# A change to a kernel

A Trainium2 kernel in raw Bass. Each change is traced through the code before it is run; then its result is given, and at the end why.

## The inputs

From the reference program:

~~~python
kernel_name = 'mk_xattn_ffn_d1_seqx_r8_2118c0'
~~~

The reference program's inputs, by name, type and shape:

~~~text
x: float32 [32, 64, 256]
ctx_512: float32 [32, 64, 64]
L0_ffn_router_w: float32 [64, 256]
L0_ffn_gate_up_proj: float32 [64, 128, 256]
L0_ffn_down_proj: float32 [64, 256, 64]
L0_ffn_shared_gate_w: float32 [64, 256]
L0_ffn_shared_up_w: float32 [64, 256]
L0_ffn_shared_down_w: float32 [256, 64]
L0_ffn_shared_expert_gate_w: float32 [1, 256]
~~~

## The kernel

This version passes the check below. Parts that the changes do not touch are left out, as marked.

~~~python
from contextlib import ExitStack
import concourse.bass as bass
from concourse import mybir
F32 = mybir.dt.float32
F32R = mybir.dt.float32r
BF16 = mybir.dt.bfloat16
I32 = mybir.dt.int32
U32 = mybir.dt.uint32
ALU = mybir.AluOpType
ACT = mybir.ActivationFunctionType
AX = mybir.AxisListType.X
P = 128
B, S, C = 32, 64, 256
KS, KD = 64, 64
KV, G, D = 8, 4, 8
T = B * S // P
CH = C // P
E, I, TOPK = 64, 64, 8
N = B * S
EPS = 1e-5
SCALE = float(D) ** -0.5
CAP = P + N
ROW = C + 2 * TOPK
FS = 3 * I + 1
TILES = -(-((N * TOPK + E * (P - 1)) // P) // 4) * 4
BIG = float(1 << 20)
WCH = 4
class Steps:
    def __init__(self, sem, *names):
        self.sem, self.names = sem, names
    def mark(self, ins, name):
        assert name in self.names
        return ins.then_inc(self.sem, 1)
# ... lines 34 to 39 stand in the diff
        for u in range(unroll):
            step(i * unroll + u if u else i * unroll, u)
    for s in range(rounds, rounds + lag):
        step(s, s % unroll)
def hold(eng, passed):
    eng.sem_inc(passed, 1)
def live(s, lag, rounds):
    return not isinstance(s, int) or 0 <= s - lag < rounds
def later(s, n):
    return not isinstance(s, int) or s >= n
RSQRT = ["v", "guess"] + [f"n{i}{c}" for i in range(3) for c in "abc"]
# ... lines 51 to 60 left out
def at(i):
    return bass.ds(i, 1)
def moe_block(nc, x, ctx_, router_w, gate_up, down, sh_gate, sh_up, sh_down, sh_weight, out):
# ... lines 64 to 67 left out
    with ExitStack() as ctx:
        def sb(name, shape, dt=F32):
            return ctx.enter_context(nc.sbuf_tensor(name, shape, dt))
        keep = dict(
            w_gu=sb("w_gu", [P, E, CH, P]),
            w_dn=sb("w_dn", [I, E, C]),
            acc=sb("acc", [P, T, C]),
            w_fs=sb("w_fs", [P, CH, FS]),
            w_sd=sb("w_sd", [I, C]),
            mean=sb("mean", [P, T, 2]),
            rstd=sb("rstd", [P, T]),
            ident=sb("ident", [P, P]),
            kvmask=sb("kvmask", [P, KV]),
            pick=sb("pick", [64, 32, 64], F32R),
            before=sb("before", [P, P], BF16),
            ones=sb("ones", [P, P], BF16),
            iota_e=sb("iota_e", [P, E]),
# ... lines 85 to 90 stand in the diff
        route(nc, keep, lists, ctx_)
        experts(nc, keep, lists, results)
        combine(nc, keep, results, out_tiles)
def prepare(nc, k, lists, x_tiles, router_w, gate_up, down, sh_gate, sh_up, sh_down, sh_weight):
    w_gu, w_dn, acc, w_fs, w_sd = k["w_gu"], k["w_dn"], k["acc"], k["w_fs"], k["w_sd"]
    mean, rstd, ident, kvmask, pick = k["mean"], k["rstd"], k["ident"], k["kvmask"], k["pick"]
    before, ones, iota_e, list_base, dest = k["before"], k["ones"], k["iota_e"], k["list_base"], k["dest"]
    chunks = E // WCH
    with ExitStack() as ctx:
        def sb(name, shape, dt=F32):
            return ctx.enter_context(nc.sbuf_tensor(f"prepare_{name}", shape, dt))
        def sem(name):
            return ctx.enter_context(nc.semaphore(f"prepare_{name}"))
# ... lines 104 to 108 left out
        stats = sb("stats", [P, T, 6])
        sel32 = sb("sel32", [64, 32])
        rs_tmp = sb("rs_tmp", [P, 3, T])
        ps_gu = [ctx.enter_context(nc.psum_tensor(f"prepare_ps_gu{u}", [P, 2, CH, P], F32)) for u in range(2)]
        ps_dn = [ctx.enter_context(nc.psum_tensor(f"prepare_ps_dn{u}", [I, 2, C], F32)) for u in range(2)]
        ps_fs = ctx.enter_context(nc.psum_tensor("prepare_ps_fs", [P, 2, FS], F32))
        ps_sd = ctx.enter_context(nc.psum_tensor("prepare_ps_sd", [I, C], F32))
# ... lines 116 to 119 left out
        passed = sem("passed")
# ... lines 121 to 124 left out
        dve_rs = Steps(sem("dve_rs"), *RSQRT)
# ... lines 126 to 140 left out
            def step(s, u):
                if later(s, 2):
                    pe_chunk.wait(sp, s - 2, "dn1")
                    hold(sp, passed)
                sp.dma_start(gu_in[u][:, :, :], gu_dram[at(s)].rearrange("n f e c -> (n f) e c")
                             ).then_inc(gu_loaded[u], 16)
                for h in range(CH):
                    sp.dma_start(dn_in[u][:, h, :, :],
                                 dn_dram[at(s), h].rearrange("n p e i -> (n p) e i")).then_inc(gu_loaded[u], 16)
# ... lines 150 to 160 left out
            def step(s, u):
                for h in range(2):
                    pe_chunk.wait(act, s, f"gu{h}")
                    act_chunk.mark(nc.scalar.copy(w_gu[:, bass.ds(s * WCH + 2 * h, 2), :, :], ps_gu[h][:, :, :, :]),
                                   f"gu{h}")
# ... lines 166 to 203 left out
            def step(s, u):
                for h in range(2):
                    pe_chunk.wait(dve, s, f"dn{h}")
                    dve_chunk.mark(dve.tensor_copy(w_dn[:, bass.ds(s * WCH + 2 * h, 2), :], ps_dn[h][:, :, :]),
                                   f"dn{h}")
# ... lines 209 to 219 left out
        def _(pool):
# ... lines 221 to 234 left out
            pool.memset(filler[:, C:C + TOPK], -1.0).then_inc(filler_made, 2)
# ... lines 236 to 246 left out
            pool.iota(iota_e[:, :], [[1, E]], base=0, channel_multiplier=0, allow_small_or_imprecise_dtypes=True)
            pool.iota(list_base[:, :], [[CAP, E]], base=P, channel_multiplier=0, allow_small_or_imprecise_dtypes=True)
            pool.iota(dest[:, :, :], [[P * TOPK, T], [1, TOPK]], base=-int(BIG), channel_multiplier=TOPK,
                      allow_small_or_imprecise_dtypes=True)
            pool.memset(k["chosen"][:, 0, :], 0.0)
def route(nc, k, lists, ctx_):
# ... lines 253 to 258 stand in the diff
        def sem(name):
            return ctx.enter_context(nc.semaphore(f"route_{name}"))
        def psum(name, shape):
            return ctx.enter_context(nc.psum_tensor(f"route_{name}", shape, F32))
# ... lines 263 to 268 stand in the diff
        q_hi = [sb(f"q_hi{u}", [P, 2, G, S], F32R) for u in range(2)]
        q_lo = [sb(f"q_lo{u}", [P, 2, G, S], F32R) for u in range(2)]
        negmax = sb("negmax", [P, 2, 4, KV])
        negmax_t = sb("negmax_t", [64, P], F32R)
        probs = [sb(f"probs{b}", [P, 4, G * S]) for b in range(2)]
        rden = sb("rden", [P, 4, KV])
# ... lines 275 to 289 stand in the diff
        silu = sb("silu", [P, I])
        hid = sb("hid", [P, I])
        hid_t = sb("hid_t", [I, P])
        top_e = sb("top_e", [P, TOPK])
# ... lines 294 to 305 stand in the diff
        ps_qb = ps_q[:, :, :].rearrange("p g (b s) -> p b g s", b=2)
        ps_s = [psum(f"ps_s{u}", [P, KV, KS]) for u in range(2)]
        ps_t = psum("ps_t", [P, 4, G * S])
        ps_v = psum("ps_v", [P, 512])
# ... lines 310 to 321 stand in the diff
        shift_made = sem("shift_made")
# ... lines 323 to 349 stand in the diff
        @block.sync
# ... lines 351 to 357 stand in the diff
                sp.dma_start(key_in[u][:, :], ctx_keys[at(s)].rearrange("n p d -> (n p) d")).then_inc(kv_loaded[u], 16)
                for c in range(2):
                    sp.dma_start(val_in[u][c * KS:(c + 1) * KS, :, :],
                                 ctx_vals[at(s)].rearrange("n t b d -> (n t) b d")).then_inc(kv_loaded[u], 16)
# ... lines 362 to 379 stand in the diff
                for c in range(2):
                    rows = slice(c * KS, (c + 1) * KS)
# ... lines 382 to 562 stand in the diff
                for b in range(2):
                    for g in range(2):
                        rows = slice(g * S, (g + 1) * S)
                        o = attn[b * S:(b + 1) * S, :].rearrange("p (v h g d) -> p h v g d", h=2, g=2, d=D)[:, :, :, g, :]
                        r = rden[rows, 2 * b:2 * b + 2, :].rearrange("p h (v o) -> p h v o", o=1)
# ... lines 568 to 640 stand in the diff
                x_t = acc[:, at(s), :].rearrange("p o c -> p (o c)")
# ... lines 642 to 666 stand in the diff
                pool.memset(vals[u][:, :, :, :], 0.0).then_inc(zeroed, 1)
            pool.wait_ge(zeroed, 2)
            for u in range(2):
# ... lines 670 to 684 stand in the diff
def experts(nc, k, lists, results):
    w_gu, w_dn, ident, ones, chosen = k["w_gu"], k["w_dn"], k["ident"], k["ones"], k["chosen"]
    with ExitStack() as ctx:
        def sb(name, shape, dt=F32):
            return ctx.enter_context(nc.sbuf_tensor(f"experts_{name}", shape, dt))
        def sem(name):
            return ctx.enter_context(nc.semaphore(f"experts_{name}"))
        def psum(name, shape):
            return ctx.enter_context(nc.psum_tensor(f"experts_{name}", shape, F32))
        U = 4
        rows = [sb(f"rows{u}", [P, ROW]) for u in range(U)]
        rows_t = [sb(f"rows_t{u}", [P, CH, P]) for u in range(2)]
        silu = [sb(f"silu{u}", [P, I]) for u in range(2)]
        hid = [sb(f"hid{u}", [P, I]) for u in range(2)]
        hid_t = [sb(f"hid_t{u}", [I, P]) for u in range(2)]
        made = [sb(f"made{u}", [P, C]) for u in range(U)]
        junk = sb("junk", [P, U, TOPK])
        goes_f = sb("goes_f", [P, U])
        goes = [sb(f"goes{u}", [P, 1], I32) for u in range(U)]
        ps_t = [psum(f"ps_t{u}", [P, CH, P]) for u in range(2)]
        ps_gu = [psum(f"ps_gu{u}", [P, 2 * I]) for u in range(2)]
        ps_h = [psum(f"ps_h{u}", [I, P]) for u in range(2)]
# ... lines 707 to 725 left out
        where = sb("where", [E, 1])
        where2 = sb("where2", [E, 1])
        where_r = sb("where_r", [E, P])
        trow = sb("trow", [1, TILES])
        passed = sem("passed")
        const = sem("const")
# ... lines 732 to 738 stand in the diff
        act_t = Steps(sem("act_t"), "t")
        pe_gu = Steps(sem("pe_gu"), "gu")
        act_s = Steps(sem("act_s"), "silu")
        dve_h = Steps(sem("dve_h"), "hid")
        pe_h = Steps(sem("pe_h"), "h")
        dve_t = Steps(sem("dve_t"), "h")
        pe_o = Steps(sem("pe_o"), "o")
        act_o = Steps(sem("act_o"), "o")
        dve_to = Steps(sem("dve_to"), "sum", "goes")
        block = ctx.enter_context(nc.Block())
        LAG = 3
# ... lines 750 to 762 left out
            def step(s, u):
                dve_to.wait(pool, s, "goes")
                act_o.wait(pool, s, "o")
                hold(pool, passed)
                pool.indirect_dma_start(
                    out=results, out_offset=bass.IndirectOffsetOnAxis(ap=goes[u][:, 0:1], axis=0),
                    in_=made[u][:, :], in_offset=None, bounds_check=N * TOPK - 1, oob_is_err=False
                ).then_inc(stored[u], 16)
# ... lines 771 to 776 left out
            def step(s, u):
                if later(s, U):
                    pe_t.wait(sp, s - U, "t")
                    hold(sp, passed)
                    dve_to.wait(sp, s - U, "sum")
                    hold(sp, passed)
                r = sp.value_load(tile_row[0:1, at(s)], min_val=0, max_val=E * CAP - P)
                sp.dma_start(rows[u][:, :], lists[bass.ds(r, P), :]).then_inc(loaded[u], 16)
# ... lines 785 to 854 left out
        def _(dve):
            def mk(ins, name):
                dve_tab.mark(ins, name)
                dve_tab.wait(dve, 0, name)
# ... lines 859 to 870 left out
            mk(dve.tensor_tensor(where[:, :], list_start[:, :], cnt[:, :], ALU.add), "where")
            mk(dve.scalar_tensor_tensor(out=where2[:, :], in0=begins[:, :], scalar=float(P), in1=where[:, :],
                                        op0=ALU.mult, op1=ALU.add), "where2")
            mk(dve.tensor_scalar(where_r[:, :], onesf[:, :], where2[:, 0:1], None, ALU.mult), "where_r")
            pe_tab.wait(dve, 0, "expert")
            mk(dve.tensor_copy(tile_exp_f[:, :], ps_o[1][:, 0:TILES]), "exp_f")
            mk(dve.tensor_copy(tile_exp[:, :], tile_exp_f[0:1, :]), "exp")
            mk(dve.tensor_tensor(trow[:, :], ps_o[0][0:1, 0:TILES], iota_j128[:, :], ALU.subtract), "trow")
            mk(dve.tensor_scalar(tile_row[:, :], trow[:, :], 0.0, None, ALU.max), "row")
            def step(s, u):
                if live(s, 0, TILES):
# ... lines 882 to 886 left out
                    dve_to.wait(dve, s, "sum")
# ... lines 888 to 890 left out
                if live(s, 1, TILES):
                    b = (u - 1) % 2
                    act_s.wait(dve, s - 1, "silu")
                    if later(s, 3):
                        pe_h.wait(dve, s - 3, "h")
                    dve_h.mark(dve.tensor_tensor(hid[b][:, :], silu[b][:, :], ps_gu[b][:, I:2 * I], ALU.mult), "hid")
                if live(s, 2, TILES):
                    b = u % 2
                    pe_h.wait(dve, s - 2, "h")
# ... lines 900 to 905 stand in the diff
    with ExitStack() as ctx:
        def sem(name):
            return ctx.enter_context(nc.semaphore(f"combine_{name}"))
        U = 2
        got = [ctx.enter_context(nc.sbuf_tensor(f"got{u}", [P, TOPK, C], F32)) for u in range(U)]
        loaded = [sem(f"loaded{u}") for u in range(U)]
        passed = sem("passed")
        summed = Steps(sem("summed"), *[f"k{j}" for j in range(TOPK)])
# ... lines 914 to 917 left out
        def _(sp):
            def step(s, u):
                if later(s, U):
                    summed.wait(sp, s - U, f"k{TOPK - 1}")
                    hold(sp, passed)
                sp.dma_start(got[u][:, :, :], by_tile[at(s)].rearrange("n p k c -> (n p) k c")).then_inc(loaded[u], 16)
# ... lines 924 to 938 left out
            def step(s, u):
                summed.wait(act, s, f"k{TOPK - 1}")
                hold(act, passed)
                act.dma_start(out_tiles[:, at(s), :], acc[:, at(s), :]).then_inc(stored, 16)
# ... lines 943 to 960 left out
~~~

## The check

Each version is built for the chip and then run in the instruction-level simulator with its race detector on. The run must end, and the outputs must be finite and agree with the reference within bounds. A version can fail by a data race, a semaphore race, a deadlock, NaN or inf, wrong values, a read of memory that it has not written, or a refusal by the build. The simulator fills memory that was never written with NaN and refuses most reads of bytes that still belong to an earlier tile.

## Change 1, to the kernel above

~~~diff
--- before.py
+++ after.py
@@ -34,6 +34,7 @@
     def wait(self, eng, rnd, name):
         eng.wait_ge(self.sem, rnd * len(self.names) + (self.names.index(name) + 1))
 def pipelined(eng, step, rounds, lag, unroll, first):
+    assert first % unroll == 0 and (rounds - first) % unroll == 0
     for s in range(first):
         step(s, s % unroll)
     with eng.Fori(first // unroll, rounds // unroll) as i:
@@ -85,6 +86,7 @@
             list_base=sb("list_base", [P, E]),
             dest=sb("dest", [P, T, TOPK]),
             weights=sb("weights", [P, T, TOPK]),
+            esum=sb("esum", [P, T]),
             chosen=sb("chosen", [P, 2, E], BF16),
         )
         prepare(nc, keep, lists, x_tiles, router_w, gate_up, down, sh_gate, sh_up, sh_down, sh_weight)
@@ -253,6 +255,7 @@
     acc, w_fs, w_sd, mean, rstd, ident = k["acc"], k["w_fs"], k["w_sd"], k["mean"], k["rstd"], k["ident"]
     kvmask, pick, before, ones = k["kvmask"], k["pick"], k["before"], k["ones"]
     iota_e, list_base, dest, weights, chosen = k["iota_e"], k["list_base"], k["dest"], k["weights"], k["chosen"]
+    esum = k["esum"]
     with ExitStack() as ctx:
         def sb(name, shape, dt=F32):
             return ctx.enter_context(nc.sbuf_tensor(f"route_{name}", shape, dt))
@@ -263,6 +266,7 @@
         key_in = [sb(f"key_in{u}", [P, KD]) for u in range(2)]
         val_in = [sb(f"val_in{u}", [P, 2, KD]) for u in range(2)]
         key_hl = sb("key_hl", [P, 2, KD], F32R)
+        key_t = [sb(f"key_t{u}", [P, P]) for u in range(2)]
         keys = [sb(f"keys{u}", [P, 2, KV, KS], F32R) for u in range(2)]
         vals = [sb(f"vals{u}", [P, 2, KV, D + 1]) for u in range(2)]
         q_tok = sb("q_tok", [P, G, 2, KD])
@@ -275,15 +279,15 @@
         attn = sb("attn", [P, C])
         st = sb("st", [P, 6])
         mv = sb("mv", [P, 2])
+        ln_v = sb("ln_v", [P, 1])
         rs2 = sb("rs2", [P, 1])
-        rs_tmp = sb("rs_tmp", [P, 3])
+        shift2 = sb("shift2", [P, 1])
+        eps = sb("eps", [P, 1])
         row = [sb(f"row{u}", [P, ROW]) for u in range(2)]
         h_t = sb("h_t", [P, CH, P])
         lg = sb("lg", [P, FS])
-        top = sb("top", [P, TOPK])
         nlmax = sb("nlmax", [P, 1])
         ex = sb("ex", [P, E])
-        esum = sb("esum", [P, 1])
         eg = sb("eg", [P, I + 1])
         den = sb("den", [P, I + 1])
         sig = sb("sig", [P, I + 1])
@@ -294,12 +298,8 @@
         idx = sb("idx", [P, TOPK], U32)
         marked = sb("marked", [P, E])
         picked = sb("picked", [P, E], BF16)
-        rsum = sb("rsum", [P, 1])
-        top_p = sb("top_p", [P, TOPK])
-        psumk = sb("psumk", [P, 1])
-        rpk = sb("rpk", [P, 1])
         slot = sb("slot", [P, E])
-        junk = sb("junk", [P, TOPK, E])
+        placed = sb("placed", [P, E])
         posf = sb("posf", [P, TOPK])
         pos = [sb(f"pos{u}", [P, TOPK], I32) for u in range(2)]
         ps_q = psum("ps_q", [P, G, P])
@@ -310,12 +310,12 @@
         ps_h = psum("ps_h", [P, 512])
         ps_l = psum("ps_l", [P, 512])
         ps_pv = ps_v[:, 0:4 * KV * (D + 1)].rearrange("p (a v d) -> p a v d", a=4, v=KV)
-        ps_rank = ps_v[:, 288:288 + E]
-        ps_max = ps_v[0:64, 352:352 + P]
-        ps_key = ps_h[:, 0:P]
-        ps_ht = ps_h[:, P:P + C].rearrange("p (c t) -> p c t", c=CH)
-        ps_hid = ps_h[0:I, 384:384 + P]
+        ps_max = ps_v[0:64, 384:384 + P]
+        ps_key = ps_h[:, 384:384 + P]
+        ps_ht = ps_h[:, 0:C].rearrange("p (c t) -> p c t", c=CH)
+        ps_hid = ps_h[0:I, C:C + P]
         ps_lg = ps_l[:, 0:FS]
+        ps_rank = ps_l[:, 0:E]
         ps_sh = ps_l[:, 256:256 + C]
         shift = sb("shift", [P, T])
         passed = sem("passed")
@@ -323,27 +323,30 @@
         zeroed = sem("zeroed")
         kv_loaded = [sem(f"kv_loaded{u}") for u in range(2)]
         scattered = [sem(f"scattered{u}") for u in range(2)]
-        act_q = Steps(sem("act_q"), "tokens", "high")
-        dve_q = Steps(sem("dve_q"), "key_high", "key_low", "low", "keys")
+        act_l = Steps(sem("act_l"), "tokens")
+        dve_l = Steps(sem("dve_l"), "high", "low")
+        pe_q = Steps(sem("pe_q"), "key", "q")
+        act_q = Steps(sem("act_q"), "key", "high")
+        dve_q = Steps(sem("dve_q"), "low", "keys")
         act_v = Steps(sem("act_v"), "vals")
-        pe_q = Steps(sem("pe_q"), "key", "q")
         pe_s = Steps(sem("pe_s"), "s0", "s1", "s2", "s3")
-        dve_s = Steps(sem("dve_s"), "s0", "s1", "s2", "s3", "copy", "high", "low")
+        dve_s = Steps(sem("dve_s"), "s0", "s1", "s2", "s3", "copy")
         pe_m = Steps(sem("pe_m"), "max")
+        dve_m = Steps(sem("dve_m"), "high", "low")
         pe_t = Steps(sem("pe_t"), "t0", "t1")
         act_t = Steps(sem("act_t"), "t0a", "t0b", "t1a", "t1b")
         pe_v = Steps(sem("pe_v"), "v0", "v1")
-        dve_v = Steps(sem("dve_v"), "recip", "attn", "sum", "stats", "mean", "row")
-        dve_rs = Steps(sem("dve_rs"), *RSQRT)
+        dve_v = Steps(sem("dve_v"), "recip", "attn", "sum", "stats", "mean")
+        act_n = Steps(sem("act_n"), "ln", "rstd", "row")
+        dve_n = Steps(sem("dve_n"), "shift")
         pe_h = Steps(sem("pe_h"), "h_t", "logits")
-        act_h = Steps(sem("act_h"), "h_t", "logits", "gates", "gate", "exp")
-        dve_g = Steps(sem("dve_g"), "den", "sig", "silu", "hid", "top", "nlmax")
-        dve_r = Steps(sem("dve_r"), "top_e", "index", "idx", "dest", "marked", "picked", "chosen", "rsum", "p",
-                      "psum", "rpk", "w")
+        act_h = Steps(sem("act_h"), "h_t", "logits", "e_gates", "e_weight", "ln", "sig", "exp")
+        dve_g = Steps(sem("dve_g"), "nlmax", "silu", "hid")
+        dve_r = Steps(sem("dve_r"), "top_e", "marked", "index", "picked", "weights", "idx", "dest", "chosen")
         pe_hid = Steps(sem("pe_hid"), "hid", "rank", "shared")
         act_hid = Steps(sem("act_hid"), "hid")
         dve_sh = Steps(sem("dve_sh"), "shared")
-        dve_p = Steps(sem("dve_p"), "slot", "posf", "pos")
+        dve_p = Steps(sem("dve_p"), "slot", "placed", "posf", "pos")
         block = ctx.enter_context(nc.Block())
         ctx_keys = ctx_.rearrange("(n b) t d -> n (b t) d", b=2)
         ctx_vals = ctx_.rearrange("(n b) t d -> n t b d", b=2)
@@ -351,7 +354,7 @@
         def _(sp):
             def step(s, u):
                 if later(s, 2):
-                    dve_q.wait(sp, s - 2, "key_low")
+                    dve_l.wait(sp, s - 2, "low")
                     hold(sp, passed)
                     act_v.wait(sp, s - 2, "vals")
                     hold(sp, passed)
@@ -362,18 +365,70 @@
             pipelined(sp, step, T, 0, 2, 2)
         def kv_wait(eng, s, u):
             eng.wait_ge(kv_loaded[u], (s - u) * 24 + 48)
+        LAG = 6
         @block.scalar
         def _(act):
-            act.wait_ge(shift_made, 1)
+            act.preload_act_table_set("natural_log_exp_and_others")
+            act.wait_ge(shift_made, 2)
             act.wait_ge(zeroed, 3)
+            def router_a(s):
+                pe_h.wait(act, s, "h_t")
+                act_h.mark(nc.scalar.copy(h_t[:, :, :], ps_ht), "h_t")
+                pe_h.wait(act, s, "logits")
+                if later(s, 1):
+                    dve_r.wait(act, s - 1, "chosen")
+                    dve_sh.wait(act, s - 1, "shared")
+                act_h.mark(nc.scalar.copy(lg[:, :], ps_lg), "logits")
+                act_h.wait(act, s, "logits")
+                act_h.mark(nc.scalar.activation(eg[:, 0:I], lg[:, E:E + I], ACT.Exp, scale=-1.0), "e_gates")
+                act_h.mark(nc.scalar.activation(eg[:, I:I + 1], lg[:, FS - 1:FS], ACT.Exp, scale=-1.0), "e_weight")
+                act_h.wait(act, s, "e_weight")
+                act_h.mark(nc.scalar.activation(den[:, :], eg[:, :], ACT.Ln, bias=1.0), "ln")
+                act_h.wait(act, s, "ln")
+                act_h.mark(nc.scalar.activation(sig[:, :], den[:, :], ACT.Exp, scale=-1.0), "sig")
+            def exps(s, b):
+                pe_t.wait(act, s, f"t{b}")
+                if later(s, 1):
+                    pe_v.wait(act, s - 1, f"v{b}")
+                for h in range(2):
+                    act_t.mark(nc.scalar.activation(probs[b][:, 2 * h:2 * h + 2, :], ps_t[:, 2 * h:2 * h + 2, :],
+                                                    ACT.Exp, scale=SCALE), f"t{b}{'ab'[h]}")
+            def router_b(s, v):
+                dve_g.wait(act, s, "nlmax")
+                act_h.mark(nc.scalar.activation(ex[:, :], lg[:, 0:E], ACT.Exp, bias=nlmax[:, 0:1],
+                                                accum_out=esum[:, at(s)]), "exp")
+            def router_c(s):
+                pe_hid.wait(act, s, "hid")
+                act_hid.mark(nc.scalar.copy(hid_t[:, :], ps_hid), "hid")
+            def prep_key(s, u):
+                pe_q.wait(act, s, "key")
+                if later(s, 2):
+                    dve_q.wait(act, s - 2, "keys")
+                act_q.mark(nc.scalar.copy(key_t[u][:, :], ps_key), "key")
             def prep(s, u):
+                pe_q.wait(act, s, "q")
+                if later(s, 2):
+                    pe_t.wait(act, s - 2, "t1")
+                act_q.mark(nc.scalar.copy(q_hi[u][:, :, :, :], ps_qb), "high")
+            def norm(s, u):
+                dve_v.wait(act, s, "mean")
+                act_n.mark(nc.scalar.activation(ln_v[:, :], mv[:, 1:2], ACT.Ln, bias=eps[:, 0:1]), "ln")
+                act_n.wait(act, s, "ln")
+                act_n.mark(nc.scalar.activation(rs2[:, :], ln_v[:, :], ACT.Exp, scale=-0.5), "rstd")
+                dve_n.wait(act, s, "shift")
+                if later(s, 2):
+                    act.wait_ge(scattered[u], (s - u) * (8 * TOPK))
+                act_n.mark(nc.scalar.activation(row[u][:, 0:C], acc[:, at(s), :].rearrange("p o c -> p (o c)"),
+                                                ACT.Identity, bias=shift2[:, 0:1], scale=rs2[:, 0:1]), "row")
+            def load(s):
                 if later(s, 1):
                     pe_q.wait(act, s - 1, "q")
                 x_t = acc[:, at(s), :].rearrange("p o (v g d) -> p g (o v) d", g=G, d=D)
                 for c in range(2):
                     ins = nc.scalar.activation(q_tok[:, :, c, :].rearrange("p g (v d) -> p g v d", d=D), x_t,
                                                ACT.Identity, bias=shift[:, at(s)], scale=rstd[:, at(s)])
-                act_q.mark(ins, "tokens")
+                act_l.mark(ins, "tokens")
+            def values(s, u):
                 kv_wait(act, s, u)
                 if later(s, 2):
                     pe_v.wait(act, s - 2, "v1")
@@ -382,181 +437,191 @@
                     src = val_in[u][rows, :, :].rearrange("p b (v c d) -> p b v c d", c=2, d=D)[:, :, :, c, :]
                     ins = nc.scalar.copy(vals[u][rows, :, c:KV:2, 0:D], src)
                 act_v.mark(ins, "vals")
-                pe_q.wait(act, s, "q")
-                if later(s, 2):
-                    pe_t.wait(act, s - 2, "t1")
-                act_q.mark(nc.scalar.copy(q_hi[u][:, :, :, :], ps_qb), "high")
-            def attend(s):
-                for b in range(2):
-                    pe_t.wait(act, s, f"t{b}")
-                    if later(s, 1):
-                        pe_v.wait(act, s - 1, f"v{b}")
-                    for h in range(2):
-                        act_t.mark(nc.scalar.activation(probs[b][:, 2 * h:2 * h + 2, :], ps_t[:, 2 * h:2 * h + 2, :],
-                                                        ACT.Exp, scale=SCALE), f"t{b}{'ab'[h]}")
-            def router_a(s):
-                pe_h.wait(act, s, "h_t")
-                act_h.mark(nc.scalar.copy(h_t[:, :, :], ps_ht), "h_t")
-                pe_h.wait(act, s, "logits")
-                if later(s, 1):
-                    dve_r.wait(act, s - 1, "w")
-                act_h.mark(nc.scalar.copy(lg[:, :], ps_lg), "logits")
-                act_h.wait(act, s, "logits")
-                act_h.mark(nc.scalar.activation(eg[:, 0:I], lg[:, E:E + I], ACT.Exp, scale=-1.0), "gates")
-                act_h.mark(nc.scalar.activation(eg[:, I:I + 1], lg[:, FS - 1:FS], ACT.Exp, scale=-1.0), "gate")
-                dve_g.wait(act, s, "nlmax")
-                act_h.mark(nc.scalar.activation(ex[:, :], lg[:, 0:E], ACT.Exp, bias=nlmax[:, 0:1],
-                                                accum_out=esum[:, 0:1]), "exp")
-            def router_b(s):
-                pe_hid.wait(act, s, "hid")
-                act_hid.mark(nc.scalar.copy(hid_t[:, :], ps_hid), "hid")
-            def step(s, u):
-                if live(s, 2, T):
-                    router_a(s - 2)
+            def step(s, u):
+                v = 1 - u
+                if live(s, 1, T):
+                    prep_key(s - 1, v)
+                if live(s, 5, T):
+                    router_a(s - 5)
+                if live(s, 3, T):
+                    exps(s - 3, 0)
+                if live(s, 5, T):
+                    router_b(s - 5, v)
+                if live(s, 3, T):
+                    exps(s - 3, 1)
+                if live(s, 5, T):
+                    router_c(s - 5)
+                if live(s, 1, T):
+                    prep(s - 1, v)
+                if live(s, 4, T):
+                    norm(s - 4, u)
                 if live(s, 0, T):
-                    prep(s, u)
-                if live(s, 2, T):
-                    router_b(s - 2)
+                    load(s)
                 if live(s, 1, T):
-                    attend(s - 1)
-            pipelined(act, step, T, 2, 2, 4)
+                    values(s - 1, v)
+            pipelined(act, step, T, LAG, 2, 8)
         @block.tensor
         def _(pe):
-            def scores(s, u):
-                act_q.wait(pe, s, "high")
-                dve_q.wait(pe, s, "keys")
-                for i in range(4):
-                    b, g2 = i // 2, i % 2
-                    if i >= 2:
-                        dve_s.wait(pe, s, f"s{i - 2}")
-                    elif later(s, 1):
-                        dve_s.wait(pe, s - 1, f"s{i + 2}")
-                    for part, q in ((0, q_hi[u]), (1, q_lo[u])):
-                        mm = pe.matmul(ps_s[i % 2][:, :, :], q[:, b, 2 * g2:2 * g2 + 2, :],
-                                       keys[u][:, b, :, :], start=part == 0, stop=part == 1)
-                    pe_s.mark(mm, f"s{i}")
-            def attend(s, u):
+            def prep_key(s):
+                if later(s, 5):
+                    act_hid.wait(pe, s - 5, "hid")
+                elif later(s, 1):
+                    act_q.wait(pe, s - 1, "key")
+                dve_l.wait(pe, s, "low")
+                pe_q.mark(pe.transpose(ps_key, key_hl[:, :, :].bitcast(F32), ident[:, :]), "key")
+            def maxima(s):
                 dve_s.wait(pe, s, "copy")
                 if later(s, 1):
                     dve_v.wait(pe, s - 1, "attn")
-                    dve_p.wait(pe, s - 1, "slot")
                 hold(pe, passed)
                 pe_m.mark(pe.transpose(ps_max, negmax[:, :, :, :], ident[:, :]), "max")
-                dve_s.wait(pe, s, "low")
-                for b in range(2):
-                    if b == 1:
-                        act_t.wait(pe, s, "t0b")
-                    elif later(s, 1):
-                        act_t.wait(pe, s - 1, "t1b")
+            def prep_q(s):
+                if later(s, 1):
+                    dve_q.wait(pe, s - 1, "low")
+                act_l.wait(pe, s, "tokens")
+                for g in range(G):
+                    mm = pe.transpose(ps_q[:, g, :], q_tok[:, g, :, :], ident[:, :])
+                pe_q.mark(mm, "q")
+            def scores(s, u, i):
+                if i == 0:
+                    act_q.wait(pe, s, "high")
+                    dve_q.wait(pe, s, "keys")
+                b, g2 = i // 2, i % 2
+                if i >= 2:
+                    dve_s.wait(pe, s, f"s{i - 2}")
+                elif later(s, 1):
+                    dve_s.wait(pe, s - 1, f"s{i + 2}")
+                for part, q in ((0, q_hi[u]), (1, q_lo[u])):
+                    mm = pe.matmul(ps_s[i % 2][:, :, :], q[:, b, 2 * g2:2 * g2 + 2, :],
+                                   keys[u][:, b, :, :], start=part == 0, stop=part == 1)
+                pe_s.mark(mm, f"s{i}")
+            def attend(s, u, b):
+                if b == 0:
+                    dve_m.wait(pe, s, "low")
+                if b == 1:
+                    act_t.wait(pe, s, "t0b")
+                elif later(s, 1):
+                    act_t.wait(pe, s - 1, "t1b")
+                for j in range(4):
+                    kj = keys[u][:, b, 2 * j:2 * j + 2, :]
+                    o = ps_t[:, j, :]
+                    pe.matmul(o, kj, q_hi[u][:, b, :, :], start=True, stop=False)
+                    pe.matmul(o, kj, q_lo[u][:, b, :, :], start=False, stop=False)
+                    for g2 in range(2):
+                        c = (2 * b + g2) * KV + 2 * j
+                        mm = pe.matmul(o[:, g2 * P:(g2 + 1) * P], pick[:, c:c + 2, :], negmax_t[:, :],
+                                       start=False, stop=g2 == 1)
+                pe_t.mark(mm, f"t{b}")
+            def weigh(s, u, b):
+                if b == 0:
+                    act_v.wait(pe, s, "vals")
+                act_t.wait(pe, s, f"t{b}b")
+                for g2 in range(2):
                     for j in range(4):
-                        kj = keys[u][:, b, 2 * j:2 * j + 2, :]
-                        o = ps_t[:, j, :]
-                        pe.matmul(o, kj, q_hi[u][:, b, :, :], start=True, stop=False)
-                        pe.matmul(o, kj, q_lo[u][:, b, :, :], start=False, stop=False)
-                        for g2 in range(2):
-                            c = (2 * b + g2) * KV + 2 * j
-                            mm = pe.matmul(o[:, g2 * P:(g2 + 1) * P], pick[:, c:c + 2, :], negmax_t[:, :],
-                                           start=False, stop=g2 == 1)
-                    pe_t.mark(mm, f"t{b}")
-                act_v.wait(pe, s, "vals")
-                for b in range(2):
-                    act_t.wait(pe, s, f"t{b}b")
-                    for g2 in range(2):
-                        for j in range(4):
-                            mm = pe.matmul(ps_pv[:, 2 * b + g2, 2 * j:2 * j + 2, :],
-                                           probs[b][:, j, g2 * P:(g2 + 1) * P], vals[u][:, b, 2 * j:2 * j + 2, :],
-                                           start=True, stop=True)
-                    pe_v.mark(mm, f"v{b}")
+                        mm = pe.matmul(ps_pv[:, 2 * b + g2, 2 * j:2 * j + 2, :],
+                                       probs[b][:, j, g2 * P:(g2 + 1) * P], vals[u][:, b, 2 * j:2 * j + 2, :],
+                                       start=True, stop=True)
+                pe_v.mark(mm, f"v{b}")
             def router_a(s, u):
-                dve_v.wait(pe, s, "row")
+                act_n.wait(pe, s, "row")
                 if later(s, 1):
                     act_hid.wait(pe, s - 1, "hid")
-                    dve_sh.wait(pe, s - 1, "shared")
+                if live(s, -4, T):
+                    act_q.wait(pe, s + 4, "key")
                 for c in range(CH):
                     mm = pe.transpose(ps_ht[:, c, :], row[u][:, c * P:(c + 1) * P], ident[:, :])
                 pe_h.mark(mm, "h_t")
+            def router_b(s, u):
                 act_h.wait(pe, s, "h_t")
+                if later(s, 1):
+                    dve_p.wait(pe, s - 1, "slot")
+                    dve_sh.wait(pe, s - 1, "shared")
                 for c in range(CH):
                     mm = pe.matmul(ps_lg, h_t[:, c, :], w_fs[:, c, :], start=c == 0, stop=c == CH - 1)
                 pe_h.mark(mm, "logits")
-            def router_b(s, u, last):
+            def router_c(s):
                 dve_g.wait(pe, s, "hid")
-                if not last:
-                    dve_q.wait(pe, s + 2, "keys")
                 hold(pe, passed)
                 pe_hid.mark(pe.transpose(ps_hid, hid[:, :], ident[:, :]), "hid")
+            def router_d(s, u):
                 dve_r.wait(pe, s, "picked")
+                act_h.wait(pe, s, "logits")
                 pe.matmul(ps_rank, before[:, :], picked[:, :], start=True, stop=False)
                 pe_hid.mark(pe.matmul(ps_rank, ones[:, :], chosen[:, u, :], start=False, stop=True), "rank")
                 act_hid.wait(pe, s, "hid")
                 pe_hid.mark(pe.matmul(ps_sh, hid_t[:, :], w_sd[:, :], start=True, stop=True), "shared")
             def step(s, u):
+                v = 1 - u
+                if live(s, 1, T):
+                    prep_key(s - 1)
+                    prep_q(s - 1)
                 if live(s, 2, T):
-                    router_a(s - 2, u)
-                if live(s, 1, T):
-                    scores(s - 1, 1 - u)
-                if live(s, 0, T):
-                    pe_q.mark(prep_key(s), "key")
-                    prep_q(s)
+                    scores(s - 2, u, 0)
+                if live(s, 3, T):
+                    maxima(s - 3)
+                if live(s, 5, T):
+                    router_a(s - 5, v)
                 if live(s, 2, T):
-                    router_b(s - 2, u, not live(s, 0, T))
-                if live(s, 1, T):
-                    attend(s - 1, 1 - u)
-            def prep_key(s):
-                if later(s, 1):
-                    dve_q.wait(pe, s - 1, "keys")
-                if later(s, 2):
-                    act_h.wait(pe, s - 2, "h_t")
-                dve_q.wait(pe, s, "key_low")
-                return pe.transpose(ps_key, key_hl[:, :, :].bitcast(F32), ident[:, :])
-            def prep_q(s):
-                if later(s, 1):
-                    dve_q.wait(pe, s - 1, "low")
-                act_q.wait(pe, s, "tokens")
-                for g in range(G):
-                    mm = pe.transpose(ps_q[:, g, :], q_tok[:, g, :, :], ident[:, :])
-                pe_q.mark(mm, "q")
-            pipelined(pe, step, T, 2, 2, 4)
+                    scores(s - 2, u, 1)
+                if live(s, 5, T):
+                    router_b(s - 5, v)
+                if live(s, 3, T):
+                    attend(s - 3, v, 0)
+                if live(s, 2, T):
+                    scores(s - 2, u, 2)
+                if live(s, 3, T):
+                    attend(s - 3, v, 1)
+                if live(s, 2, T):
+                    scores(s - 2, u, 3)
+                if live(s, 5, T):
+                    router_c(s - 5)
+                if live(s, 3, T):
+                    weigh(s - 3, v, 0)
+                    weigh(s - 3, v, 1)
+                if live(s, 5, T):
+                    router_d(s - 5, v)
+            pipelined(pe, step, T, LAG, 2, 8)
         @block.vector
         def _(dve):
+            dve.memset(eps[:, :], EPS).then_inc(shift_made, 1)
             nc.vector.scalar_tensor_tensor(out=shift[:, :], in0=mean[:, :, 0], scalar=-1.0, in1=rstd[:, :],
                                            op0=ALU.mult, op1=ALU.mult).then_inc(shift_made, 1)
-            def prep(s, u):
+            def load(s, u):
                 kv_wait(dve, s, u)
                 if later(s, 1):
                     pe_q.wait(dve, s - 1, "key")
-                dve_q.mark(dve.tensor_copy(key_hl[:, 0, :], key_in[u][:, :]), "key_high")
-                dve_q.wait(dve, s, "key_high")
-                dve_q.mark(dve.tensor_tensor(key_hl[:, 1, :], key_in[u][:, :], key_hl[:, 0, :].bitcast(F32),
-                                             ALU.subtract), "key_low")
-            def prep_b(s, u):
+                dve_l.mark(dve.tensor_copy(key_hl[:, 0, :], key_in[u][:, :]), "high")
+                dve_l.wait(dve, s, "high")
+                dve_l.mark(dve.tensor_tensor(key_hl[:, 1, :], key_in[u][:, :], key_hl[:, 0, :].bitcast(F32),
+                                             ALU.subtract), "low")
+            def prep(s, u):
                 if later(s, 2):
                     pe_t.wait(dve, s - 2, "t1")
                 act_q.wait(dve, s, "high")
                 dve_q.mark(dve.tensor_tensor(q_lo[u][:, :, :, :], ps_qb, q_hi[u][:, :, :, :].bitcast(F32),
                                              ALU.subtract), "low")
-                pe_q.wait(dve, s, "key")
-                src = ps_key.rearrange("p (b o t) -> p b o t", b=2, o=1).broadcast_to([P, 2, KV, KS])
+                act_q.wait(dve, s, "key")
+                src = key_t[u][:, :].rearrange("p (b o t) -> p b o t", b=2, o=1).broadcast_to([P, 2, KV, KS])
                 msk = kvmask[:, :].rearrange("p (a v o) -> p a v o", a=1, o=1).broadcast_to([P, 2, KV, KS])
                 dve_q.mark(dve.tensor_tensor(keys[u][:, :, :, :], src, msk, ALU.mult), "keys")
-            def maxima(s):
-                for i in range(4):
-                    pe_s.wait(dve, s, f"s{i}")
-                    if i == 0 and later(s, 1):
-                        pe_m.wait(dve, s - 1, "max")
-                    dve_s.mark(dve.tensor_reduce(negmax[:, 0, i, :], ps_s[i % 2][:, :, :], AX, ALU.max, negate=True),
-                               f"s{i}")
+            def maximum(s, i):
+                pe_s.wait(dve, s, f"s{i}")
+                if i == 0 and later(s, 1):
+                    pe_m.wait(dve, s - 1, "max")
+                dve_s.mark(dve.tensor_reduce(negmax[:, 0, i, :], ps_s[i % 2][:, :, :], AX, ALU.max, negate=True),
+                           f"s{i}")
+            def maxima_copy(s):
                 dve_s.wait(dve, s, "s3")
                 dve_s.mark(dve.tensor_copy(negmax[:, 1, :, :], negmax[:, 0, :, :]), "copy")
-            def spread_maxima(s):
+            def maxima_split(s):
                 pe_m.wait(dve, s, "max")
                 if later(s, 1):
                     pe_t.wait(dve, s - 1, "t1")
-                dve_s.mark(dve.tensor_copy(negmax_t[:, :], ps_max), "high")
-                dve_s.wait(dve, s, "high")
-                dve_s.mark(dve.tensor_tensor(negmax_t[32:64, :], ps_max[32:64, :], negmax_t[32:64, :].bitcast(F32),
+                dve_m.mark(dve.tensor_copy(negmax_t[:, :], ps_max), "high")
+                dve_m.wait(dve, s, "high")
+                dve_m.mark(dve.tensor_tensor(negmax_t[32:64, :], ps_max[32:64, :], negmax_t[32:64, :].bitcast(F32),
                                              ALU.subtract), "low")
-            def attend(s, u):
+            def divide(s):
                 pe_v.wait(dve, s, "v1")
                 dve_v.mark(dve.reciprocal(rden[:, :, :], ps_pv[:, :, :, D]), "recip")
                 dve_v.wait(dve, s, "recip")
@@ -568,73 +633,67 @@
                         ins = dve.tensor_tensor(o, ps_pv[rows, 2 * b:2 * b + 2, :, 0:D],
                                                 r.broadcast_to([S, 2, KV, D]), ALU.mult)
                 dve_v.mark(ins, "attn")
+            def residual(s):
+                x_t = acc[:, at(s), :].rearrange("p o c -> p (o c)")
+                act_l.wait(dve, s, "tokens")
                 dve_v.wait(dve, s, "attn")
+                dve_v.mark(dve.tensor_tensor(x_t, x_t, attn[:, :], ALU.add), "sum")
+            def norm(s, part):
                 x_t = acc[:, at(s), :].rearrange("p o c -> p (o c)")
-                act_q.wait(dve, s, "tokens")
-                dve_v.mark(dve.tensor_tensor(x_t, x_t, attn[:, :], ALU.add), "sum")
-                dve_v.wait(dve, s, "sum")
-                hold(dve, passed)
-                dve_v.mark(dve.bn_stats(st[:, :], x_t), "stats")
-                dve_v.wait(dve, s, "stats")
-                hold(dve, passed)
-                dve_v.mark(dve.bn_aggr(mv[:, :], st[:, :]), "mean")
-                if later(s, 2):
-                    dve.wait_ge(scattered[u], (s - u) * (8 * TOPK))
-                dve_v.wait(dve, s, "mean")
-                rsqrt(dve, dve_rs, s, rs2[:, :], mv[:, 1:2], rs_tmp[:, 0:1], rs_tmp[:, 1:2], rs_tmp[:, 2:3])
-                dve_v.mark(dve.tensor_scalar(row[u][:, 0:C], x_t, mv[:, 0:1], rs2[:, 0:1], ALU.subtract, ALU.mult),
-                           "row")
+                if part == 0:
+                    dve_v.wait(dve, s, "sum")
+                    hold(dve, passed)
+                    dve_v.mark(dve.bn_stats(st[:, :], x_t), "stats")
+                elif part == 1:
+                    dve_v.wait(dve, s, "stats")
+                    if later(s, 1):
+                        act_n.wait(dve, s - 1, "rstd")
+                    hold(dve, passed)
+                    dve_v.mark(dve.bn_aggr(mv[:, :], st[:, :]), "mean")
+                else:
+                    act_n.wait(dve, s, "rstd")
+                    if later(s, 1):
+                        act_n.wait(dve, s - 1, "row")
+                    dve_n.mark(dve.scalar_tensor_tensor(out=shift2[:, :], in0=mv[:, 0:1], scalar=-1.0, in1=rs2[:, :],
+                                                        op0=ALU.mult, op1=ALU.mult), "shift")
             def gates(s):
                 act_h.wait(dve, s, "logits")
-                act_h.wait(dve, s, "gate")
-                dve_g.mark(dve.tensor_scalar(den[:, :], eg[:, :], 1.0, None, ALU.add), "den")
-                dve_g.wait(dve, s, "den")
-                dve_g.mark(dve.reciprocal(sig[:, :], den[:, :]), "sig")
-                dve_g.wait(dve, s, "sig")
+                dve_g.mark(dve.tensor_reduce(nlmax[:, :], lg[:, 0:E], AX, ALU.max, negate=True), "nlmax")
+                act_h.wait(dve, s, "sig")
                 dve_g.mark(dve.tensor_tensor(silu[:, :], lg[:, E:E + I], sig[:, 0:I], ALU.mult), "silu")
+            def hidden(s):
                 dve_g.wait(dve, s, "silu")
                 dve_g.mark(dve.tensor_tensor(hid[:, :], silu[:, :], lg[:, E + I:E + 2 * I], ALU.mult), "hid")
-                dve_g.mark(dve.max(top[:, :], lg[:, 0:E]), "top")
-                dve_g.wait(dve, s, "top")
-                dve_g.mark(dve.tensor_scalar(nlmax[:, :], top[:, 0:1], -1.0, None, ALU.mult), "nlmax")
             def choose(s, u):
                 act_h.wait(dve, s, "exp")
                 hold(dve, passed)
                 dve_r.mark(dve.max(top_e[:, :], ex[:, :]), "top_e")
                 dve_r.wait(dve, s, "top_e")
                 hold(dve, passed)
+                dve_r.mark(dve.match_replace(marked[:, :], top_e[:, :], ex[:, :], -1.0), "marked")
                 dve_r.mark(dve.max_index(idx[:, :], top_e[:, :], ex[:, :]), "index")
+                dve_r.wait(dve, s, "marked")
+                if later(s, 1):
+                    pe_hid.wait(dve, s - 1, "rank")
+                dve_r.mark(dve.tensor_scalar(picked[:, :], marked[:, :], 0.0, None, ALU.is_lt), "picked")
+                dve_r.mark(dve.tensor_copy(weights[:, at(s), :].rearrange("p o k -> p (o k)"), top_e[:, :]), "weights")
                 dve_r.wait(dve, s, "index")
                 dve_r.mark(dve.tensor_copy(row[u][:, C:C + TOPK], idx[:, :]), "idx")
                 dve_r.mark(dve.tensor_copy(row[u][:, C + TOPK:ROW], dest[:, at(s), :].rearrange("p o k -> p (o k)")),
                            "dest")
-                dve_r.mark(dve.match_replace(marked[:, :], top_e[:, :], ex[:, :], -1.0), "marked")
-                dve_r.wait(dve, s, "marked")
-                if later(s, 1):
-                    pe_hid.wait(dve, s - 1, "rank")
-                dve_r.mark(dve.tensor_scalar(picked[:, :], marked[:, :], 0.0, None, ALU.is_lt), "picked")
                 dve_r.wait(dve, s, "picked")
                 dve_r.mark(dve.tensor_tensor(chosen[:, 1 - u, :], chosen[:, u, :], picked[:, :], ALU.add), "chosen")
-                dve_r.mark(dve.reciprocal(rsum[:, :], esum[:, :]), "rsum")
-                dve_r.wait(dve, s, "rsum")
-                dve_r.mark(dve.tensor_scalar(top_p[:, :], top_e[:, :], rsum[:, 0:1], None, ALU.mult), "p")
-                dve_r.wait(dve, s, "p")
-                dve_r.mark(dve.tensor_reduce(psumk[:, :], top_p[:, :], AX, ALU.add), "psum")
-                dve_r.wait(dve, s, "psum")
-                dve_r.mark(dve.reciprocal(rpk[:, :], psumk[:, :]), "rpk")
-                dve_r.wait(dve, s, "rpk")
-                dve_r.mark(dve.tensor_scalar(weights[:, at(s), :].rearrange("p o k -> p (o k)"), top_p[:, :],
-                                             rpk[:, 0:1], None, ALU.mult), "w")
             def places(s, u):
-                pe_hid.wait(dve, s, "rank")
+                pe_hid.wait(dve, s, "shared")
                 dve_p.mark(dve.tensor_tensor(slot[:, :], ps_rank, list_base[:, :], ALU.add), "slot")
                 dve_p.wait(dve, s, "slot")
-                for j in range(TOPK):
-                    ins = dve.scalar_tensor_tensor(out=junk[:, j, :], in0=iota_e[:, :],
-                                                   scalar=row[u][:, C + j:C + j + 1], in1=slot[:, :],
-                                                   op0=ALU.is_equal, op1=ALU.mult, accum_out=posf[:, j:j + 1])
-                dve_p.mark(ins, "posf")
+                dve_p.mark(dve.tensor_tensor(placed[:, :], slot[:, :], picked[:, :], ALU.mult), "placed")
+                dve_p.wait(dve, s, "placed")
+                hold(dve, passed)
+                dve_p.mark(dve.max(posf[:, :], placed[:, :]), "posf")
                 dve_p.wait(dve, s, "posf")
+                if later(s, 2):
+                    dve.wait_ge(scattered[u], (s - u) * (8 * TOPK))
                 dve_p.mark(dve.tensor_copy(pos[u][:, :], posf[:, :]), "pos")
             def shared(s):
                 pe_hid.wait(dve, s, "shared")
@@ -642,25 +701,44 @@
                 dve_sh.mark(dve.scalar_tensor_tensor(out=x_t, in0=ps_sh, scalar=sig[:, I:I + 1], in1=x_t,
                                                      op0=ALU.mult, op1=ALU.add), "shared")
             def step(s, u):
+                v = 1 - u
+                if live(s, 6, T):
+                    shared(s - 6)
+                if live(s, 4, T):
+                    divide(s - 4)
+                if live(s, 3, T):
+                    maxima_split(s - 3)
+                if live(s, 2, T):
+                    maximum(s - 2, 0)
+                if live(s, 4, T):
+                    residual(s - 4)
+                if live(s, 2, T):
+                    maximum(s - 2, 1)
+                if live(s, 4, T):
+                    norm(s - 4, 0)
+                if live(s, 5, T):
+                    gates(s - 5)
+                if live(s, 2, T):
+                    maximum(s - 2, 2)
+                if live(s, 4, T):
+                    norm(s - 4, 1)
+                if live(s, 5, T):
+                    hidden(s - 5)
+                if live(s, 2, T):
+                    maximum(s - 2, 3)
+                if live(s, 5, T):
+                    choose(s - 5, v)
+                if live(s, 2, T):
+                    maxima_copy(s - 2)
+                if live(s, 1, T):
+                    prep(s - 1, v)
+                if live(s, 4, T):
+                    norm(s - 4, 2)
+                if live(s, 5, T):
+                    places(s - 5, v)
                 if live(s, 0, T):
-                    prep(s, u)
-                if live(s, 2, T):
-                    gates(s - 2)
-                if live(s, 1, T):
-                    maxima(s - 1)
-                if live(s, 2, T):
-                    choose(s - 2, u)
-                if live(s, 0, T):
-                    prep_b(s, u)
-                if live(s, 2, T):
-                    places(s - 2, u)
-                if live(s, 1, T):
-                    spread_maxima(s - 1)
-                if live(s, 2, T):
-                    shared(s - 2)
-                if live(s, 1, T):
-                    attend(s - 1, 1 - u)
-            pipelined(dve, step, T, 2, 2, 4)
+                    load(s, u)
+            pipelined(dve, step, T, LAG, 2, 8)
         @block.gpsimd
         def _(pool):
             for u in range(2):
@@ -670,15 +748,13 @@
                 for c in range(2):
                     ins = pool.memset(vals[u][c * KS:(c + 1) * KS, :, c:KV:2, D:D + 1], 1.0)
             ins.then_inc(zeroed, 1)
-            def scatter(s, u):
+            def step(s, u):
                 dve_p.wait(pool, s, "pos")
                 hold(pool, passed)
                 for j in range(TOPK):
                     pool.indirect_dma_start(
                         out=lists, out_offset=bass.IndirectOffsetOnAxis(ap=pos[u][:, j:j + 1], axis=0),
                         in_=row[u][:, :], in_offset=None).then_inc(scattered[u], 16)
-            def step(s, u):
-                scatter(s, u)
             pipelined(pool, step, T, 0, 2, 2)
             for u in range(2):
                 pool.wait_ge(scattered[u], T // 2 * TOPK * 16)
@@ -732,7 +808,8 @@
         const_chain = sem("const_chain")
         pe_tab = Steps(sem("pe_tab"), "count", "ends", "row", "expert")
         dve_tab = Steps(sem("dve_tab"), "count", "fits", "tiles", "tiles_b", "ends", "begins", "ended", "own",
-                        "where", "where2", "where_r", "exp_f", "exp", "trow", "row")
+                        "where", "where2", "where_r", "exp_f", "exp", "trow", "row", "recip", "probs", "total",
+                        "recip2", "weights")
         loaded = [sem(f"loaded{u}") for u in range(U)]
         stored = [sem(f"stored{u}") for u in range(U)]
         pe_t = Steps(sem("pe_t"), "t")
@@ -900,6 +977,14 @@
                     if later(s, 4):
                         pe_o.wait(dve, s - 4, "o")
                     dve_t.mark(dve.tensor_copy(hid_t[b][:, :], ps_h[b][:, :]), "h")
+            weights, total = k["weights"], k["esum"]
+            def over(v):
+                return v[:, :].rearrange("p (t o) -> p t o", o=1).broadcast_to([P, T, TOPK])
+            mk(dve.reciprocal(total[:, :], total[:, :]), "recip")
+            mk(dve.tensor_tensor(weights[:, :, :], weights[:, :, :], over(total), ALU.mult), "probs")
+            mk(dve.tensor_reduce(total[:, :], weights[:, :, :], AX, ALU.add), "total")
+            mk(dve.reciprocal(total[:, :], total[:, :]), "recip2")
+            mk(dve.tensor_tensor(weights[:, :, :], weights[:, :, :], over(total), ALU.mult), "weights")
             pipelined(dve, step, TILES, LAG, U, 2 * U)
 def combine(nc, k, results, out_tiles):
     acc, weights = k["acc"], k["weights"]
~~~

### Trace

1. Hunks in diff order.
- `pipelined` gains an assert.
- `esum` becomes a kept [P, T] buffer. `key_t`, `ln_v`, `shift2`, `eps` and `placed` are added. `top`, `rs_tmp`, `junk`, `rsum`, `top_p`, `psumk` and `rpk` go.
- In `ps_h`, `ps_ht` takes 0:256, `ps_hid` 256:384 and `ps_key` 384:512. `ps_max` moves to 384:512 of `ps_v`. `ps_rank` moves into `ps_l`, over `ps_lg`.
- The `Steps` lists are rewritten: `act_l`, `dve_l`, `dve_m`, `act_n` and `dve_n` are new, `dve_rs` goes.
- The ACT, PE and DVE programs of `route` become six stages deep. The second rsqrt and the sigmoid become Ln/Exp on ACT.
- `places` uses `placed` and `dve.max`.
- `experts` gets five extra `dve_tab` marks that normalise `weights`.

2. Assert and loop bounds. T = 32·64/128 = 16. The ACT, PE and DVE loops of `route` have first 8 and unroll 2, so 8 % 2 = 0 and (16−8) % 2 = 0. `Fori(4, 8)` covers s = 8..15 and the tail is 16..21. TILES = ceil(24512/128) = 192, and (192−8) % 4 = 0. Inside the loop `live` and `later` are always true; the smallest tiles are s−6 = 2 and s−5 = 3, satisfying `later(s, 2)`. `live(s, -4, T)` names tiles 7..14, all real. In the tail, tile 15 is routed at s = 20 and its `shared` runs at s = 21. The bounds close.

3. Parity. Offsets 1, 3 and 5 take `v`, offsets 2 and 4 take `u`, in all three programs. `scattered` gets 8·16 = 128 per tile, and (s−u)·64 for tile 4 in slot 0 is 256, the two earlier tiles 0 and 2. This is exact, and no later scatter can fill it early, since tile 4's scatter follows its own `row`.

4. Mark order against name order. `act_h`: h_t, logits, e_gates, e_weight, ln, sig, exp; `router_a` then `router_b` issue exactly that. `dve_r`: top_e, marked, index, picked, weights, idx, dest, chosen; `choose` issues them so. `dve_g`: nlmax, silu, hid agree. `act_q`: key, high agree, since `prep_key(s - 1, v)` and `prep(s - 1, v)` are in one step. `dve_v`, `act_n`, `pe_hid`, `dve_p` also agree. No wait counts the wrong instruction.

5. Does the `ps_h` bank collide? The key transpose for tile k waits `act_hid.wait(pe, s - 5, "hid")`, the last ACT read of that bank in the previous step. For k ≥ 5 the older key copy was awaited by the previous step's `router_a` through `act_q.wait(pe, s + 4, "key")`; for k = 1..4 the `elif` awaits it. `router_a` waits for this step's key copy before writing `ps_ht`, and `router_b` waits `h_t` before `router_c` writes `ps_hid`. No PE write meets an ACT read.

6. Does `ps_l` survive the overlap of `ps_rank` and `ps_lg`? `router_d` waits `act_h.wait(pe, s, "logits")`, so the logits are copied first. The rank pair ends before `ps_sh` starts. The Trainium skill's PSUM page says `first_mm` clears bits of the whole bank but not data, so the finished rank values remain. `slot` waits `pe_hid` "shared", so DVE never reads the bank while the shared matmul writes. The next logits wait for both `slot` and `shared` of s−1. Closed.

7. `ps_v`. `maxima(s)` waits `dve_v.wait(pe, s - 1, "attn")`, so `ps_pv` has been read; `attend(s, u, 0)` waits `dve_m` "low" before `weigh` writes. Closed.

8. Can a step deadlock? Take s = 10.
- PE: key 9, q 9, scores0 of 8, maxima 7 (needs divide 6, early in DVE's step), router_a 5 (needs row 5 from ACT step 9 and key copy 9), scores1, logits 5 (needs DVE shared 4, first in its step), attend0 of 7 (needs the split).
- DVE: max0 and max1 of 8 then follow, and gates 5 needs ACT's sig, before which ACT waits only on PE. Max2 needs scores2, after attend0, which needs nothing later on DVE.
- ACT: exps0, then exp 5 (needs nlmax), then exps1 (needs attend1, which needs t0b). Scores3 follows attend1; hidden precedes max3 and feeds router_c.
- Then choose, picked, rank; q high 9, mean 6, rstd 6, shift 6 and row 6 form a forward chain. `places` needs shared 5, which needs ACT's hid copy, before `prep`.
Every edge points to earlier code in the step or to an earlier step. No cycle.

9. WAR on single buffers.
- `lg`, `ex`: the ACT copy waits `dve_r` "chosen" of s−1. `sig` waits `dve_sh` "shared" of s−1.
- `mv`: `bn_aggr` waits `act_n` "rstd" of s−1, after Ln read it. `shift2` waits "row" of s−1. `rs2`: its DVE reader precedes "row" through "shift".
- `key_t[u]` waits `dve_q` "keys" of s−2; `q_hi[u]` waits `pe_t` "t1" of s−2.
- `picked` and `chosen[1 - u]` wait `pe_hid` "rank" of s−1.
- `row[u]` columns C and up have no direct scatter wait on DVE; the exp that `choose` awaits follows ACT's `row`, which awaited `scattered[u]`. The order holds.
- `hid`: its writer depends on logits(s), issued on PE after the hid transpose of s−1, and matmuls complete in order.

10. RAW on DVE. `placed` reads `picked` (awaited) and `slot` (awaited); `posf` and `pos` await as well. The wait on "picked" does not cover idx and dest, but the Trainium skill calls the VectorE queue strict FIFO, and the later `pos` instruction on that queue carries the semaphore the pool awaits. It also follows waits on slot, placed and posf. Closed.

11. Does `dve.max` scramble positions? `placed` is the slot where chosen and 0 elsewhere; slots are at least 128 and at most about 139264, exact in fp32. The top 8 come in descending position rather than in j order. The scatter writes the same whole `row[u]` to each position, carrying all idx and dest, so only the set matters. Values are unchanged.

12. Weights. `choose` stores `top_e`, and `accum_out=esum[:, at(s)]` writes a column per tile. All 16 columns are written in `route`. In `experts` recip, probs, total, recip2, weights repeat the old arithmetic; `mk` waits after each, and the names are appended after "row", so existing indices do not move. In-place operands coincide exactly.

13. New ACT arithmetic. exp(−0.5·ln(var+eps)) is rstd, bias `shift2` = −mean·rstd, and exp(−ln(1+e^−x)) is the sigmoid. `eps` is made before `shift_made` reaches 2, which ACT awaits. The Trainium skill's table-set section lists exp and ln in one set with copy and identity as filler. Whether the builder accepts `preload_act_table_set` and the immediate `bias=1.0` is not settled by the printed lines; the ISA takes immediate biases. SBUF shrinks overall: `junk` frees 2 KiB and `key_t` takes 1 KiB.

14. Weighing. No race, cycle or wrong value was found. The riskiest new access is the rank matmul writing over `ps_lg` in `ps_l`; `act_h.wait(pe, s, "logits")` and the `slot`/`shared` waits in `router_b` close it. The remaining doubt is a builder restriction or a same-engine subtlety. The forecast is a pass.

Verdict before the run: it passes the check (chance of passing: 80 in 100).

### Result

The version passed the check.

## Why change 1 passed

A near version failed with a data race:

~~~text
RaceCondition: Single-core race (core 0)
READ(route_idx) without proper synchronization with prior op WRITE(route_idx) which is DVE instruction #146, but this READ is only synchronized with DVE instructions through #145.
Prior Instruction I-2421 : DVE MaxIndex out=[dt.uint32@route_idx_set:[[8, 128], [1, 8]]] in=[dt.float32@route_top_e_set:[[8, 128], [1, 8]], dt.float32@route_ex_set:[[64, 128], [1, 64]]]  update:S[route_dve_r]++1
Current Instruction I-2425 : DVE TensorCopy out=[dt.float32@route_row0_set+256:[[272, 128], [1, 8]]] in=[dt.uint32@route_idx_set:[[8, 128], [1, 8]]]  update:S[route_dve_r]++1
~~~

From that version to this one:

~~~diff
--- before.py
+++ after.py
@@ -678,7 +678,9 @@
                 dve_r.mark(dve.tensor_scalar(picked[:, :], marked[:, :], 0.0, None, ALU.is_lt), "picked")
                 dve_r.mark(dve.tensor_copy(weights[:, at(s), :].rearrange("p o k -> p (o k)"), top_e[:, :]), "weights")
+                dve_r.wait(dve, s, "index")
                 dve_r.mark(dve.tensor_copy(row[u][:, C:C + TOPK], idx[:, :]), "idx")
                 dve_r.mark(dve.tensor_copy(row[u][:, C + TOPK:ROW], dest[:, at(s), :].rearrange("p o k -> p (o k)")),
                            "dest")
+                dve_r.wait(dve, s, "picked")
                 dve_r.mark(dve.tensor_tensor(chosen[:, 1 - u, :], chosen[:, u, :], picked[:, :], ALU.add), "chosen")
             def places(s, u):
~~~

One place that is easy to break is `choose`, where the change reorders the DVE instructions. `max_index` now issues third, after `marked`. The `marked` wait (8s + 2) therefore covers `top_e` and `marked`, but not `index` (8s + 3). The copy that reads `idx` is safe only because `dve_r.wait(dve, s, "index")` stands before it. Likewise `dve_r.wait(dve, s, "picked")` (8s + 4) orders the `chosen` add behind the write of `picked`.

The near version lacks both waits. Its message names the first pair: `MaxIndex`, DVE instruction #146, writes `route_idx`, while the `TensorCopy` into `route_row0` is synchronized only through #145, which fits the `marked` wait. A second race on `picked` is likely but not run.

The deciding rule fits the message: a DVE read of bytes that an earlier DVE instruction wrote needs a wait that reaches its writer, or an explicit drain between the two. The VectorE page agrees that a same-engine read-after-write is not safe from the DRAIN. It also says that one intervening DVE op removed its measured stale read. Two ops, `picked` and `weights`, stand between here, so the checker is stricter than that measurement and the near version's effect on a chip is open. The kernel before the change had the same two waits.

The trace in hindsight. The forecast was right. One clause of step 8 is false: before `sig`, ACT does not wait only on PE. `router_a` also waits `dve_r` "chosen" and `dve_sh` "shared" of s−1, and `prep_key` waits `dve_q` "keys" of s−2. At s = 10 these are chosen 4 and keys 7, from earlier DVE steps, and shared 4, the first work in DVE's step, so there is still no cycle. The trace also did not check the two waits that the near version lacks: step 4 checked the order of the `dve_r` marks, and step 10 took up `placed`, `picked`, `posf` and `pos`, but neither named the `idx` read behind `dve_r.wait(dve, s, "index")`, nor the `chosen` read. Step 14 chose the `ps_l` overlap as riskiest; no run shown tests removing its waits. Step 10 rested the scatter's view of `idx` and `dest` on queue order plus the later `pos` semaphore, which the passing run accepts in the simulator. Step 13's open doubts, `preload_act_table_set` and `bias=1.0`, are settled for the build.

To carry over. When DVE instructions on one counted semaphore are reordered, recount for each same-engine read whether the last wait before it reaches the mark of the instruction that wrote those bytes.
